# A change to a kernel

A Trainium2 kernel in raw Bass. Each change is traced through the code before it is run; then its result is given, and at the end why.

## The inputs

The reference program's inputs, by name, type and shape:

~~~text
x: float32 [32, 128, 128]
ctx_768: float32 [32, 77, 96]
mask_BxS2_bk0: bool [32, 77]
L0_xattn_Wq: float32 [128, 512]
L0_xattn_Wk: float32 [96, 512]
L0_xattn_Wv: float32 [96, 512]
L0_xattn_Wo: float32 [512, 128]
L0_xattn_bo: float32 [128]
L0_ffn_wg: float32 [128, 8]
L0_ffn_w1: float32 [8, 128, 512]
L0_ffn_b1: float32 [8, 512]
L0_ffn_w2: float32 [8, 512, 128]
L0_ffn_b2: float32 [8, 128]
L1_xattn_Wq: float32 [128, 1024]
L1_xattn_Wk: float32 [96, 1024]
L1_xattn_Wv: float32 [96, 1024]
L1_xattn_Wo: float32 [1024, 128]
L1_xattn_bo: float32 [128]
L1_ffn_router_w: float32 [128, 8]
L1_ffn_w_in: float32 [8, 128, 128]
L1_ffn_b_in: float32 [8, 128]
L1_ffn_w_out: float32 [8, 128, 128]
L1_ffn_b_out: float32 [8, 128]
L2_xattn_Wq: float32 [128, 128]
L2_xattn_bq: float32 [128]
L2_xattn_Wk: float32 [96, 128]
L2_xattn_bk: float32 [128]
L2_xattn_Wv: float32 [96, 128]
L2_xattn_bv: float32 [128]
L2_ffn_router_w: float32 [128, 8]
L2_ffn_router_b: float32 [8]
L2_ffn_w1: float32 [8, 128, 1024]
L2_ffn_w2: float32 [8, 512, 128]
L3_xattn_ln_x_g: float32 [96]
L3_xattn_ln_x_b: float32 [96]
L3_xattn_ln_l_g: float32 [128]
L3_xattn_ln_l_b: float32 [128]
L3_xattn_qn_g: float32 [64]
L3_xattn_kn_g: float32 [64]
L3_xattn_Wq: float32 [128, 128]
L3_xattn_Wkv: float32 [256, 96]
L3_xattn_Wlkv: float32 [256, 128]
L3_xattn_Wo: float32 [128, 128]
L3_xattn_bo: float32 [128]
L3_ffn_w_gate: int32 [384, 128]
L3_ffn_w_up: int32 [384, 128]
L3_ffn_w_down: int32 [128, 384]
~~~

## The kernel

This version passes the check below. Parts that the changes do not touch are left out, as marked.

~~~python
from contextlib import ExitStack
import concourse.bass as bass
from concourse import mybir
F32 = mybir.dt.float32
I32 = mybir.dt.int32
U8 = mybir.dt.uint8
U32 = mybir.dt.uint32
ALU = mybir.AluOpType
ACT = mybir.ActivationFunctionType
AX = mybir.AxisListType
ds = bass.ds
P = 128
NB = 32
D = 128
S2 = 77
DC = 96
HD = 64
NE = 8
G = 4
NG = NB // G
# ... lines 21 to 26 stand in the diff
FLT_MAX = 3.4028234663852886e38
BANK = 512
ENGINES = 4
LAST = 9
def at_least(eng, sem, value):
    if isinstance(value, int) and value <= 0:
        return
    eng.wait_ge(sem, value)
def within(n, low, high):
    return not isinstance(n, int) or low <= n < high
def steps(eng, step, total, head, tail, by=2):
    for n in range(head):
        step(n, n % by)
    with eng.Fori(head // by, (total - tail) // by) as i:
        for u in range(by):
            step(i * by + u, u)
    for n in range(total - tail, total):
        step(n, n % by)
class Stage:
    def __init__(self, sem):
# ... lines 47 to 53 left out
        self.xall = sem("xall")
        self.ctx = sem("ctx")
# ... lines 56 to 63 left out
        self.t_ps = sem("t_ps")
        self.t_sb = sem("t_sb")
# ... lines 66 to 101 left out
        self.w1 = sem("w1")
# ... lines 103 to 120 left out
class Loads:
    def __init__(self, sem):
        self.first = sem("first")
        self.ctx = sem("ctx")
# ... lines 125 to 137 left out
class Constants:
    def __init__(self, sem):
# ... lines 140 to 143 left out
        self.cleared = sem("cleared")
        self.slots = sem("slots")
def build(nc, t, out):
    with ExitStack() as ctx:
        def sb(name, shape, dt=F32):
            return ctx.enter_context(nc.sbuf_tensor("sb_" + name, shape, dt))
        X = sb("X", [P, NB, D])
        ctxT = sb("ctxT", [DC, NB * S2])
        ident = sb("ident", [P, P])
        raw = sb("raw", [P, 10752])
        work = sb("work", [P, 5600])
        score = sb("score", [P, 2, 16 * S2])
        fold = sb("fold", [P, 16 * P + 16 * D])
        foldT = fold[0:DC, 0:16 * P]
        foldV = fold[0:DC, 16 * P:]
        ctx_b = sb("ctx_b", [DC, 2, G * S2])
        xn = sb("xn", [P, G, D])
        xnT = sb("xnT", [P, 2, G * P])
# ... lines 162 to 171 left out
        xall = sb("xall", [P, NB * P])
        hid = sb("hid", [P, 2, 4, BANK])
        w1 = sb("w1", [P, 2, 1024])
# ... lines 175 to 189 left out
        gtop = sb("gtop", [P, 2, NB])
# ... lines 191 to 204 left out
        bank = [ctx.enter_context(nc.psum_tensor(f"bank{i}", [P, BANK], F32)) for i in range(8)]
        def sems(kind, prefix):
            return kind(lambda n: ctx.enter_context(nc.semaphore(f"{prefix}_{n}")))
        stage = [sems(Stage, "even"), sems(Stage, "odd")]
        passed = ctx.enter_context(nc.semaphore("passed"))
        phase_done = ctx.enter_context(nc.semaphore("phase_done"))
        loads = sems(Loads, "load")
        const = sems(Constants, "const")
        def phase_start(eng, k):
            if k > 0:
                eng.wait_ge(phase_done, ENGINES * k)
# ... lines 216 to 225 left out
        slots_x = nc.dram_tensor("slots_x", (SPARE + 2 * NB * P, D), F32, kind="Internal").ap()
        slots_y = nc.dram_tensor("slots_y", (SPARE, D), F32, kind="Internal").ap()
        def tile(n):
            return X[:, ds(n, 1), :].rearrange("p a d -> p (a d)")
# ... lines 230 to 238 left out
        def ln_rstd(pool, s, n, u, g):
            pool.wait_ge(s.mv, (n + 1) * g)
            pool.tensor_tensor(ve[:, u, 0:g], mv[:, u, 0:g, 1], epss[:, 0:g], ALU.add).then_inc(s.ve, 1)
            pool.wait_ge(s.ve, n + 1)
            pool.tensor_tensor(rstd[:, u, 0:g], ve[:, u, 0:g], mhalf[:, 0:g], ALU.pow).then_inc(s.rstd, 1)
        def ln_apply(dve, s, n, u, g, transposed):
            dve.wait_ge(s.rstd, n + 1)
            at_least(dve, transposed, n)
            for i in range(g):
                ins = dve.tensor_scalar(xn[:, i, :], tile(n * g + i), mv[:, u, i, 0:1],
                                        rstd[:, u, i:i + 1], ALU.subtract, ALU.mult)
            ins.then_inc(s.xn, 1)
        class Attention:
            def __init__(self, layer, phase, heads):
                self.layer, self.phase, self.heads = layer, phase, heads
                self.chunks = heads // 4
                self.load = (loads.attn0, loads.attn1)[layer]
                o = 0 if layer else 7168
                self.wqT = raw[0:HD, o:o + heads * D].rearrange("p (h d) -> p h d", h=heads)
                self.woh = raw[HD:P, o:o + heads * D].rearrange("p (h d) -> p h d", h=heads)
                o += heads * D
                self.wkT = raw[0:HD, o:o + heads * DC].rearrange("p (h d) -> p h d", h=heads)
                self.wvT = raw[HD:P, o:o + heads * DC].rearrange("p (h d) -> p h d", h=heads)
                self.bias = obias[:, layer, :]
# ... lines 263 to 269 stand in the diff
        def ring(a, kind, c):
            return bank[RING[(kind * a.chunks + c) % 3]]
        def ring_free(pe, a, n, kind, c):
            s, k = a.s, kind * a.chunks + c - 3
            back = 0
# ... lines 275 to 284 stand in the diff
            pe.wait_ge(const.ready, 3)
            for j in range(2 * a.chunks):
                if j >= 3:
                    pe.wait_ge(s.fold_sb, j - 2)
                for i in range(4):
                    h = 4 * (j % a.chunks) + i
                    lhs, rhs = (a.wkT, a.wqT) if j < a.chunks else (a.wvT, a.woh)
# ... lines 292 to 294 left out
            pe.wait_ge(s.fold_sb, 2 * a.chunks)
        def attn_fold_act(act, a):
            for j in range(2 * a.chunks):
                act.wait_ge(a.fold_s.fold_ps, j + 1)
                c = j % a.chunks
                dst = foldT if j < a.chunks else foldV
                nc.scalar.copy(dst[:, c * BANK:(c + 1) * BANK], bank[FOLD[a.layer][j % 3]][0:DC, :])\
                    .then_inc(a.fold_s.fold_sb, 1)
        def attn_pe(pe, a):
            s, C, W = a.s, a.chunks, 4 * S2
# ... lines 305 to 324 stand in the diff
                                  start=True, stop=True).then_inc(s.v_ps, 1)
                    pe.wait_ge(s.probs, n)
                    for c in range(C):
                        ring_free(pe, a, n, 2, c)
                        for i in range(4):
                            h = 4 * c + i
                            ins = pe.transpose(ring(a, 2, c)[0:S2, i * P:(i + 1) * P],
                                               score[:, 1 - u, h * S2:(h + 1) * S2], ident[:, :])
# ... lines 333 to 342 stand in the diff
                    pe.wait_ge(s.pt_sb, n * C)
                    at_least(pe, s.added, n - 1)
                    for h in range(a.heads):
# ... lines 346 to 366 stand in the diff
                        act.wait_ge(s.pt_ps, (n - 1) * C + c + 1)
                        nc.scalar.copy(probsT[:, c * BANK:(c + 1) * BANK], ring(a, 2, c)[0:S2, :]).then_inc(s.pt_sb, 1)
                if within(n, 0, NB):
                    for c in range(C):
# ... lines 371 to 377 stand in the diff
            phase_start(pool, a.phase)
            clear_last_phase(pool, a.phase)
            def fetch(n, u):
                at_least(pool, s.v_ps, (n - 1) * C)
                pool.tensor_copy(ctx_b[:, u, 0:S2], ctxT[:, ds(n * S2, S2)]).then_inc(s.ctx, 1)
            def gather(m, u):
                at_least(pool, s.second_added, m - 1)
                pool.tensor_copy(slot_now[:, u, :], slot_out[:, :].rearrange("p (k b) -> p k b", k=2)[:, :, ds(m, 1)]
# ... lines 386 to 391 left out
            pool.wait_ge(loads.ctx, 16)
# ... lines 393 to 399 left out
            def step(n, u):
                if within(n, 0, NB - 1):
                    ln_rstd(pool, s, n + 1, 1 - u, 1)
                    fetch(n + 1, 1 - u)
                if a.layer and within(n, 0, NB - 3):
                    gather(n + 3, 1 - u)
            steps(pool, step, NB + 1, 2, 5)
            phase_end(pool)
        def attn_dve(dve, a):
            s, C, H, W = a.s, a.chunks, a.heads, 4 * S2
            phase_start(dve, a.phase)
            dve.wait_ge(loads.first, 16)
            def arrive(m, u):
# ... lines 413 to 415 left out
                for k, added in enumerate((s.first_added, s.second_added)):
                    dve.scalar_tensor_tensor(out=tile(m), in0=arrived[:, u, k, :], scalar=gtop[:, k, ds(m, 1)],
                                             in1=tile(m), op0=ALU.mult, op1=ALU.add).then_inc(added, 1)
# ... lines 419 to 424 left out
            def step(n, u):
                if within(n, 1, NB + 1):
                    at_least(dve, s.y_ps, n - 1)
                    for c in range(C):
                        dve.wait_ge(s.v_ps, (n - 1) * C + c + 1)
                        dve.tensor_copy(vals[:, c * BANK:(c + 1) * BANK], ring(a, 1, c)[0:S2, :]).then_inc(s.v_sb, 1)
# ... lines 431 to 435 left out
                if within(n, 0, NB):
                    at_least(dve, s.pt_ps, (n - 1) * C)
                    for c in range(C):
                        dve.wait_ge(s.s_ps, n * C + c + 1)
                        dve.reduce_max(top[:, 4 * c:4 * c + 4], heads_of(bank[c][:, 0:W]), AX.X).then_inc(s.top, 1)
# ... lines 441 to 446 left out
                if within(n, 0, NB):
                    for c in range(C):
                        e = heads_of(score[:, u, c * W:(c + 1) * W])
                        dve.wait_ge(s.ex, n * C + c + 1)
                        dve.reduce_sum(tot[:, 4 * c:4 * c + 4], e, AX.X).then_inc(s.tot, 1)
# ... lines 452 to 455 left out
                    dve.tensor_tensor(e, e, rec[:, 0:H].unsqueeze(2).to_broadcast([P, H, S2]),
                                      ALU.mult).then_inc(s.probs, 1)
                if a.layer == 0 and isinstance(n, int) and n == 1:
                    dve.wait_ge(const.bias, 16 * 4)
                if within(n, 1, NB + 1):
                    dve.wait_ge(s.y_ps, n)
                    x = tile(n - 1)
                    dve.tensor_tensor(x, bank[7][:, 0:D], x, ALU.add).then_inc(s.added, 1)
                    dve.wait_ge(s.added, n)
                    dve.tensor_tensor(x, x, a.bias, ALU.add).then_inc(s.x, 1)
# ... lines 466 to 471 left out
        def attn2_pe(pe):
# ... lines 473 to 475 left out
            def step(n, u):
                if within(n, 0, NG):
# ... lines 478 to 482 left out
                    pe.wait_ge(s.ctx, n + 1)
# ... lines 484 to 488 left out
                    pe.matmul(bank[1][:, :], l2w[:, 0, :], xnT[:, 0, :], start=True, stop=True).then_inc(s.q_ps, 1)
# ... lines 490 to 519 left out
        def attn2_act(act):
# ... lines 521 to 523 left out
            def step(n, u):
                if within(n, 0, NG):
                    act.wait_ge(s.xt_ps, n + 1)
                    at_least(act, s.q_ps, n)
                    nc.scalar.copy(xnT[:, 0, :], bank[0][:, :]).then_inc(s.xt_sb, 1)
                    act.wait_ge(s.k_ps, n + 1)
                    at_least(act, s.s_ps, n)
                    nc.scalar.activation(k2, bank[2][:, 0:G * S2], ACT.Identity, bias=l2b[:, 1:2]).then_inc(s.k_sb, 1)
                    act.wait_ge(s.q_ps, n + 1)
                    nc.scalar.activation(q2, bank[1][:, :], ACT.Identity, bias=l2b[:, 0:1]).then_inc(s.q_sb, 1)
                if within(n, 1, NG + 1):
                    act.wait_ge(s.v_ps, n)
                    at_least(act, s.y_ps, n - 1)
                    nc.scalar.copy(v2, bank[3][0:S2, :]).then_inc(s.v_sb, 1)
                    act.wait_ge(s.pt_ps, n)
                    nc.scalar.copy(pT2, bank[5][0:S2, :]).then_inc(s.pt_sb, 1)
                if within(n, 0, NG):
                    act.wait_ge(s.shift, n + 1)
                    e = score[:, u, 0:G * S2]
                    nc.scalar.activation(e, e, ACT.Exp, scale=D ** -0.5).then_inc(s.ex, 1)
            steps(act, step, NG + 1, 2, 3)
            phase_end(act)
        def attn2_pool(pool):
# ... lines 547 to 549 left out
            def fetch(n, u):
                at_least(pool, s.v_ps, n - 1)
                pool.tensor_copy(ctx_b[:, u, :], ctxT[:, ds(n * G * S2, G * S2)]).then_inc(s.ctx, 1)
            fetch(0, 0)
            ln_rstd(pool, s, 0, 0, G)
            def step(n, u):
                if within(n, 0, NG - 1):
                    ln_rstd(pool, s, n + 1, 1 - u, G)
                    fetch(n + 1, 1 - u)
            steps(pool, step, NG + 1, 2, 3)
            phase_end(pool)
        def attn2_dve(dve):
# ... lines 562 to 566 left out
            def step(n, u):
# ... lines 568 to 570 left out
                if within(n, 0, NG):
# ... lines 572 to 574 left out
                    dve.reduce_max(top[:, 0:G], sc, AX.X).then_inc(s.top, 1)
# ... lines 576 to 580 left out
                if within(n, 0, NG):
                    dve.wait_ge(s.ex, n + 1)
                    dve.reduce_sum(tot[:, 0:G], e, AX.X).then_inc(s.tot, 1)
# ... lines 584 to 586 left out
                    dve.tensor_tensor(e, e, rec[:, 0:G].unsqueeze(2).to_broadcast([P, G, S2]),
                                      ALU.mult).then_inc(s.probs, 1)
# ... lines 589 to 609 left out
        def context_stats_dve(dve, s):
            dve.wait_ge(loads.ctxn, 32)
            with dve.Fori(0, NG) as n:
                for i in range(G):
                    dve.bn_stats(bnc[:, ds(n * G + i, 1), :].rearrange("p a k -> p (a k)"),
                                 ctxn[:, ds(n * G + i, 1), :].rearrange("p a c -> p (a c)")).then_inc(s.c_bn, 1)
# ... lines 616 to 618 left out
        def context_stats_pool(pool, s):
            pool.wait_ge(s.c_mv, NB)
            pool.tensor_scalar(vec, mvc[:, :, 1], EPS, None, ALU.add).then_inc(s.c_ve, 1)
# ... lines 622 to 654 left out
        def ctx3_act(act):
# ... lines 656 to 659 left out
            def step(n, u):
                if within(n, 0, NG):
                    act.wait_ge(s.xt_ps, n + 1)
                    at_least(act, s.qkv_ps, n - 1)
                    nc.scalar.activation(xnT[0:DC, u, 0:G * S2], bank[0][0:DC, 0:G * S2], ACT.Identity,
                                         bias=l3g[0:DC, 1:2], scale=l3g[0:DC, 0:1]).then_inc(s.xt_sb, 1)
                if within(n, 2, NG + 2):
                    act.wait_ge(s.kt_ps, n - 1)
                    nc.scalar.copy(kc[:, ds((n - 2) * G * S2, G * S2)], bank[5][:, 0:G * S2]).then_inc(s.kt_sb, 1)
                if within(n, 0, NG):
                    act.wait_ge(s.qkv_ps, n + 1)
                    at_least(act, s.ss, n)
                    for i in range(2):
                        nc.scalar.activation(sq[0:S2, i * 256:(i + 1) * 256].rearrange("p (b c) -> p b c", b=2),
                                             kv_view(0, 128, 1 + 2 * u + i), ACT.Square).then_inc(s.sq, 1)
                    for i in range(2):
                        nc.scalar.copy(vc[:, ds(n * G + 2 * i, 2), :], kv_view(128, 256, 1 + 2 * u + i))\
                            .then_inc(s.v_sb, 1)
# ... lines 678 to 706 left out
            def step(n, u):
                if within(n, 1, NG + 1):
                    dve.wait_ge(s.sr2, n)
                    dve.wait_ge(s.v_sb, 2 * n)
                    for i in range(2):
                        ins = dve.tensor_tensor(
                            qkn[0:S2, 1 - u, i * 256:(i + 1) * 256].rearrange("p (b h d) -> p b h d", b=2, h=2),
                            kv_view(0, 128, 3 - 2 * u + i).rearrange("p b (h d) -> p b h d", h=2),
                            sr2[0:S2, 4 * i:4 * i + 4].rearrange("p (b h) -> p b h", b=2).unsqueeze(3)
                            .to_broadcast([S2, 2, 2, HD]), ALU.mult)
                    ins.then_inc(s.qk, 1)
                if within(n, 0, NG - 1):
                    apply(n + 1, 1 - u)
                if within(n, 0, NG):
                    dve.wait_ge(s.sq, 2 * n + 2)
                    dve.reduce_sum(ss[0:S2, :], sq[0:S2, :].rearrange("p (h d) -> p h d", d=HD), AX.X)\
                       .then_inc(s.ss, 1)
                    dve.wait_ge(s.ss, n + 1)
                    dve.tensor_scalar(sr[0:S2, :], ss[0:S2, :], 1.0 / HD, RMS_EPS ** 2, ALU.mult, ALU.max)\
                       .then_inc(s.sr, 1)
# ... lines 727 to 742 left out
        def attn3_pe(pe):
# ... lines 744 to 746 left out
            def step(n, q):
# ... lines 748 to 768 left out
                if within(n, 1, N3 + 1):
                    pe.wait_ge(s.kt_sb, n)
                    pe.wait_ge(s.ctx, n)
# ... lines 772 to 784 left out
                if within(n, 2, N3 + 2):
# ... lines 786 to 793 left out
                    pe.wait_ge(s.xall, n - 1)
# ... lines 795 to 808 left out
        def attn3_act(act):
            s = s3
            phase_start(act, PH3X)
            def step(n, q):
# ... lines 813 to 846 left out
                if within(n, 2, N3 + 2):
                    act.wait_ge(s.o_ps, n - 1)
                    at_least(act, s.y_ps, n - 2)
                    nc.scalar.copy(oT3, bank[7][:, 0:2 * P]).then_inc(s.o_sb, 1)
            steps(act, step, N3 + 2, 4, 6, by=4)
            phase_end(act)
        def attn3_pool(pool):
# ... lines 854 to 864 left out
            def step(n, u):
                if within(n, 0, N3):
                    pool.wait_ge(s.sr, n + 1)
                    pool.tensor_tensor(sr2[:, :], sr[:, :], mhalf[:, 0:8], ALU.pow).then_inc(s.sr2, 1)
                if within(n, 0, N3 - 1):
                    rstds(n + 1, 1 - u)
                if within(n, 0, N3):
                    at_least(pool, s.s_ps, n - 1)
                    pool.tensor_copy(k3[:, u, :, 0:S2], kc[:, ds(n * g3 * S2, g3 * S2)]
                                     .rearrange("p (t j) -> p t j", t=2)).then_inc(s.ctx, 1)
                if within(n, 1, N3 + 1):
                    at_least(pool, s.o_ps, n - 2)
                    pool.tensor_copy(vcs[:, 1 - u, :, :], vc[:, ds((n - 1) * g3, g3), :]).then_inc(s.xall, 1)
            steps(pool, step, N3 + 1, 4, 3)
            phase_end(pool)
        def attn3_dve(dve):
# ... lines 881 to 889 left out
            def step(n, u):
                if within(n, 1, N3 + 1):
# ... lines 892 to 896 left out
                    for h in range(2):
                        dve.tensor_tensor(e[:, :, h, 0:S2], sbank(h)[:, :, 0:S2], mb, ALU.add).then_inc(s.m2, 1)
                        dve.reduce_max(ltop[:, :, h], sbank(h)[:, :, S2:KL], AX.X).then_inc(s.m3, 1)
                    dve.wait_ge(s.m2, n * 2)
                    dve.reduce_max(ctop, e[:, :, :, 0:S2], AX.X).then_inc(s.m3, 1)
# ... lines 902 to 910 left out
                if within(n, 0, N3):
                    dve.wait_ge(s.sq, n + 1)
                    dve.reduce_sum(ss[:, :], sq[:, :].rearrange("p (h d) -> p h d", d=HD), AX.X).then_inc(s.ss, 1)
                    dve.wait_ge(s.ss, n + 1)
                    dve.tensor_scalar(sr[:, :], ss[:, :], 1.0 / HD, RMS_EPS ** 2, ALU.mult, ALU.max).then_inc(s.sr, 1)
# ... lines 916 to 937 left out
                if within(n, 1, N3 + 1):
                    dve.wait_ge(s.ex, n)
                    et = e.rearrange("p t h j -> p (t h) j")
                    dve.reduce_sum(tot[:, 0:4], et, AX.X).then_inc(s.tot, 1)
# ... lines 942 to 944 left out
                    dve.tensor_tensor(et, et, rec[:, 0:4].unsqueeze(2).to_broadcast([P, 4, KL]),
                                      ALU.mult).then_inc(s.probs, 1)
# ... lines 947 to 980 left out
        def front_act(act, f):
            s = f.s
            def front(n, u):
                act.wait_ge(s.xt_ps, n + 1)
                if not f.sorted:
                    nc.scalar.copy(xall[:, ds(n * G * P, G * P)], bank[7 * u][:, :]).then_inc(s.xall, 1)
                if f.ranks:
                    at_least(act, s.l_ps, n - 1)
                nc.scalar.copy(xnT[:, u, :], bank[7 * u][:, :]).then_inc(s.xt_sb, 1)
                if f.sorted:
                    act.wait_ge(s.xn, n + 1)
                    nc.scalar.copy(tokens[:, ds(n * G, G), :], xn2[:, u, :, :]).then_inc(s.xall, 1)
# ... lines 993 to 998 left out
        def front_dve(dve, f):
# ... lines 1000 to 1012 left out
            def front(n, u):
# ... lines 1014 to 1017 left out
                if f.ranks and within(n, 1, NG + 1):
                    dve.wait_ge(s.l_ps, n)
                    dst = lg[:, ds((n - 1) * G, G), :]
                    src = bank[2 - u][:, 0:G * NE].rearrange("p (g e) -> p g e", g=G)
# ... lines 1022 to 1024 left out
                    else:
                        dve.tensor_copy(dst, src).then_inc(s.lg, 1)
# ... lines 1027 to 1038 left out
        def ffn_sp(sp, f, w1_of, w2_of, b1_of):
            s = f.s
            phase_start(sp, f.phase)
            def load(e, p, wait):
# ... lines 1043 to 1045 left out
                sp.dma_start(w1[:, p, 0:n], w1_of(e)).then_inc((s.w0, s.w1)[p], 16)
                sp.dma_start(w2[:, p, 0:f.chunks, :], w2_of(e)).then_inc((s.w0, s.w1)[p], 16)
                sp.dma_start(b1[:, p, 0:f.chunks], b1_of(e)).then_inc((s.w0, s.w1)[p], 16)
# ... lines 1049 to 1053 left out
        def ffn_pe(pe, f):
# ... lines 1055 to 1076 left out
            pe.wait_ge(s.xall, NG)
            pe.sem_inc(s.y_ps, 2)
            def expert(e, p, i):
                if f.experts == 1:
                    pe.wait_ge(s.w0, 1)
                else:
                    pe.wait_ge((s.w0, s.w1)[p], i * 48 + 48)
                def step(g, u):
                    it = e * NG + g
                    if within(g, 0, NG):
                        for c in range(C):
                            slot = chunk_at(f, u, c)
                            pe.wait_ge(s.h, it * C + c + 1)
                            for half in range(2 if f.gated else 1):
                                o = (half * C + c) * P
                                ins = pe.matmul(up_bank(f, slot, half)[:, :], w1[:, p, o:o + P],
                                                xall[:, ds(g * G * P, G * P)], start=True, stop=True)
                            ins.then_inc(s.up_ps, 1)
                    if within(g, 1, NG + 1):
                        pe.wait_ge(s.h, it * C + R)
                        pe.wait_ge(s.x, it)
                        for i in range(G):
                            for c in range(C):
                                ins = pe.matmul(bank[6 + (1 - u)][:, i * D:(i + 1) * D],
                                                hid[:, 1 - u, c, i * P:(i + 1) * P], w2[:, p, c, :],
                                                start=(c == 0), stop=(c == C - 1))
                        ins.then_inc(s.y_ps, 1)
# ... lines 1104 to 1106 left out
        def ffn_act(act, f):
# ... lines 1108 to 1110 left out
            if f.biased:
                def bias(n, u):
                    act.wait_ge(s.gt_ps, n + 1)
                    at_least(act, s.bb_ps, n)
                    nc.scalar.copy(gT[:, :], bank[5][0:NE, :]).then_inc(s.gt_sb, 1)
# ... lines 1116 to 1118 left out
            def expert(e, p, i):
                if f.experts > 1:
                    act.wait_ge((s.w0, s.w1)[p], i * 48 + 48)
                def step(g, u):
                    it = e * NG + g
                    act.wait_ge(s.y_ps, it + 1)
                    for c in range(C):
                        src = up_bank(f, chunk_at(f, u, c))[:, :]
                        act.wait_ge(s.up_ps, it * C + c + 1)
                        if f.gated:
                            act.wait_ge(s.h, it * C + c - 1 + R)
                            nc.scalar.activation(silu[:, c % 2 if C % 2 == 0 else (u + c) % 2, :], src,
                                                 ACT.Silu).then_inc(s.act, 1)
                        elif f.biased:
                            nc.scalar.activation(hid[:, u, c, :], src, f.func, bias=b1[:, p, c:c + 1])\
                                .then_inc(s.h, 1)
# ... lines 1135 to 1143 left out
        def softmax_and_choice(dve, f):
            s = f.s
            done = [0]
            def link(ins):
                done[0] += 1
                ins.then_inc(s.gate_step, 1)
                dve.wait_ge(s.gate_step, done[0])
# ... lines 1151 to 1154 left out
            src = lg[:, :, :]
# ... lines 1156 to 1202 left out
        b2all = work[:, 0:NE * D]
        xin = score[:, :, 0:BANK]
        yout = silu
        second = hid[:, :, :, :].rearrange("p a b c -> p (a b c)")
        tokens = xall[:, :].rearrange("p (b d) -> p b d", d=D)
        def sorted_front_pe(pe, f):
            s = f.s
            phase_start(pe, f.phase)
# ... lines 1211 to 1215 left out
            pe.wait_ge(const.ready, 3)
            pe.matmul(bank[3][:, :], upper[:, :], flat, start=True, stop=True)
            pe.matmul(bank[4][:, :], ones[:, :], flat, start=True, stop=True).then_inc(s.cnt_ps, 1)
        def sorted_front_act(act, f):
            s = f.s
            phase_start(act, f.phase)
            front_act(act, f)
        def sorted_front_pool(pool, f):
            s = f.s
            phase_start(pool, f.phase)
            clear_last_phase(pool, f.phase)
            front_pool(pool, f)
            pool.iota(iota_i[:, 0:NT], [[P, NT]], base=0, channel_multiplier=0).then_inc(s.counts, 1)
            if f.layer == 0:
                pool.iota(iota_i[:, 40:104], [[P, 2 * NB]], base=SPARE, channel_multiplier=1).then_inc(s.counts, 1)
# ... lines 1231 to 1237 stand in the diff
                    pool.indirect_dma_start(slots_x, bass.IndirectOffsetOnAxis(ap=slot_in[:, c:c + 1], axis=0),
                                            tokens[:, b, :], None).then_inc(loads.scattered, 16)
        def all_stored(pool, f, out0, out1):
            s = f.s
            pool.wait_ge(loads.scattered, 16 * f.scatters)
            pool.wait_ge(s.out0, 16 * out0)
            pool.wait_ge(s.out1, 16 * out1)
        def gather2(pool, g):
            for b in range(g * G, (g + 1) * G):
                pool.indirect_dma_start(tokens[:, b, :], None, slots_y,
                                        bass.IndirectOffsetOnAxis(ap=slot_out[:, b:b + 1], axis=0))\
                    .then_inc(loads.gathered[b // 8], 16)
        def sorted_front_dve(dve, f):
            s = f.s
            phase_start(dve, f.phase)
            dve.wait_ge(f.load, 16 * f.loads)
            front_dve(dve, f)
            link, done = softmax_and_choice(dve, f)
            per_e = pref[:, :].rearrange("p (e n) -> p e n", e=NE)
            def places():
                dve.wait_ge(s.cnt_ps, 1)
                link(dve.tensor_tensor_scan(pref[:, :], first[:, :], bank[4][:, :], 0.0, ALU.mult, ALU.add))
                if f.layer == 2:
# ... lines 1261 to 1267 left out
                    link(dve.reduce_sum(base, c3, AX.X))
                    link(dve.tensor_scalar(base, base, float(P), None, ALU.mult))
                    link(dve.tensor_tensor_scan(tiles_of, ones[:, 0:NE], base, 0.0, ALU.mult, ALU.add))
# ... lines 1271 to 1282 left out
                link(dve.tensor_tensor(pref[:, :], pref[:, :], bank[3][:, :], ALU.add))
            by_choice = flat.rearrange("p (e n) -> p n e", e=NE)
            places()
            if f.layer == 0:
                link(dve.tensor_tensor(gtmp[:, :], gtop[:, 0, :], gtop[:, 1, :], ALU.add))
                link(dve.reciprocal(gtmp[:, :], gtmp[:, :]))
                link(dve.tensor_tensor(gtop[:, :, :], gtop[:, :, :],
                                       gtmp[:, :].unsqueeze(1).to_broadcast([P, 2, NB]), ALU.mult))
                kept = lg[:, :, :].rearrange("p b e -> p (b e)")
                link(dve.tensor_tensor(slot_all, pref[:, :], flat, ALU.mult))
                link(dve.reduce_sum(slot_f, slot_all.rearrange("p (e n) -> p n e", e=NE), AX.X))
                link(dve.tensor_scalar(keep, slot_f, float(CAP), None, ALU.is_le))
                link(dve.tensor_tensor(gtop[:, :, :].rearrange("p k b -> p (k b)"),
                                       gtop[:, :, :].rearrange("p k b -> p (k b)"), keep, ALU.mult))
            link(dve.tensor_tensor(per_e, per_e, base.unsqueeze(2).to_broadcast([P, NE, 2 * NB]), ALU.add))
            link(dve.tensor_tensor(flat, flat, pref[:, :], ALU.mult))
            link(dve.reduce_sum(slot_f, by_choice, AX.X))
            link(dve.tensor_scalar(slot_f, slot_f, 1.0, None, ALU.subtract))
            if f.layer == 0:
                link(dve.tensor_tensor(slot_f, slot_f, keep, ALU.mult))
                link(dve.tensor_tensor(slot_g, spare, keep, ALU.mult))
                link(dve.tensor_tensor(slot_g, spare, slot_g, ALU.subtract))
                link(dve.tensor_tensor(slot_g, slot_f, slot_g, ALU.add))
# ... lines 1306 to 1308 left out
                link(dve.tensor_copy(slot_out[:, 0:NB], slot_f[:, 0:NB]))
                link(dve.tensor_copy(slot_in[:, 0:NB], slot_f[:, 0:NB]))
            assert done[0] == SLOTTED[f.layer], done[0]
        SLOTTED = {0: 38, 2: 30}
        compare = xin_free = score[:, 1, 512:512 + NE * NT]
        slot_all = score[:, 1, 512:1024]
        def back2_dve(dve):
# ... lines 1316 to 1324 stand in the diff
        def parity_out(s, j):
            return (s.out0, s.out1)[j % 2]
        def sorted0_sp(sp, f):
            s = f.s
            phase_start(sp, f.phase)
            sp.dma_start(b2all.rearrange("p (e d) -> p e d", e=NE), t["L0_b2"].partition_broadcast(P)).then_inc(f.load, 16)
            def weights(e, p):
                w = (s.w0, s.w1)[p]
                sp.dma_start(w1[:, p, 0:4 * P], row(t["L0_w1"], e)).then_inc(w, 16)
                sp.dma_start(w2[:, p, :, :], expert_w2(t["L0_w2"], e)).then_inc(w, 16)
                sp.dma_start(b1[:, p, :], row(t["L0_b1"], e)).then_inc(w, 16)
            def load(m, j):
# ... lines 1337 to 1342 stand in the diff
            load(0, 0)
            load(1, 1)
            def step(m, j):
                if within(m, 0, N0 - 2):
                    sp.wait_ge(s.in_ps, m + 1)
                    load(m + 2, j)
                if within(m, 2, N0 + 2):
                    sp.wait_ge(s.y_sb, m - 1)
                    sp.dma_start(slots_y[ds((m - 2) * BANK, BANK), :].rearrange("(t p) d -> p t d", p=P),
                                 yout[:, j % 2, :].rearrange("p (t d) -> p t d", d=D)).then_inc(parity_out(s, j), 16)
                if j % 2 == 1 and within(m, 3, N0 - 2):
                    weights((m + 1) // 2 if isinstance(m, int) else (m - j) // 2 + (j + 1) // 2,
                            ((j + 1) // 2) % 2)
            steps(sp, step, N0 + 2, 4, 6, by=4)
        def sorted0_pe(pe, f):
# ... lines 1358 to 1367 left out
            def step(n, j):
                u = j % 2
                if within(n, 0, N0):
                    p = j // 2
                    pe.wait_ge((s.w0, s.w1)[p], 12 * (n - j) + 48)
                    pe.wait_ge(s.in_sb, n + 1)
                    for c in range(4):
                        at_least(pe, s.h, 4 * (n - 1) + c + 1)
                        pe.matmul(bank[1 + c][:, :], w1[:, p, c * P:(c + 1) * P], xnT[:, u, :], start=True, stop=True)\
                          .then_inc(s.up_ps, 1)
                if within(n, 0, N0 - 1):
                    turn(n + 1, j + 1)
                if within(n, 1, N0 + 1):
                    p = ((j - 1) % 4) // 2
                    pe.wait_ge(s.h, 4 * n)
                    at_least(pe, s.y_sb, n - 2)
                    for i in range(4):
                        for c in range(4):
                            ins = pe.matmul(bank[6 - u][:, i * D:(i + 1) * D], hid[:, 1 - u, c, i * P:(i + 1) * P],
                                            w2[:, p, c, :], start=(c == 0), stop=(c == 3))
                    ins.then_inc(s.y_ps, 1)
# ... lines 1389 to 1392 left out
        def sorted0_act(act, f):
# ... lines 1394 to 1396 left out
            def turn(m, j):
                act.wait_ge(s.in_ps, m + 1)
                at_least(act, s.up_ps, 4 * (m - 1))
                nc.scalar.copy(xnT[:, j % 2, :], bank[0][:, :]).then_inc(s.in_sb, 1)
            turn(0, 0)
            def step(n, j):
                act.wait_ge((s.w0, s.w1)[j // 2], 12 * (n - j) + 48)
                at_least(act, s.y_ps, n - 1)
                for c in range(4):
                    act.wait_ge(s.up_ps, 4 * n + c + 1)
                    nc.scalar.activation(hid[:, j % 2, c, :], bank[1 + c][:, :], ACT.Relu,
                                         bias=b1[:, j // 2, c:c + 1]).then_inc(s.h, 1)
                if within(n, 0, N0 - 1):
                    turn(n + 1, j + 1)
# ... lines 1411 to 1419 left out
            def step(m, j):
                dve.wait_ge(s.y_ps, m + 1)
                at_least(dve, parity_out(s, j), 8 * (m - j % 2))
                e = m // 2 if isinstance(m, int) else (m - j) // 2 + j // 2
                dve.tensor_tensor(yout[:, j % 2, :].rearrange("p (t d) -> p t d", d=D),
                                  bank[5 + j % 2][:, :].rearrange("p (t d) -> p t d", d=D),
                                  b2all[:, ds(e * D, D)].unsqueeze(1).to_broadcast([P, 4, D]), ALU.add)\
                   .then_inc(s.y_sb, 1)
            steps(dve, step, N0, 4, 4, by=4)
            phase_end(dve)
        def sorted2_sp(sp, f):
# ... lines 1431 to 1433 left out
            def load(m, u):
                sp.dma_start(xin[:, u, 0:D], slots_x[ds(m * P, P), :]).then_inc(parity_in(s, u), 16)
            load(0, 0)
            load(1, 1)
            def step(m, u):
                if within(m, 0, NT - 2):
                    sp.wait_ge(s.in_ps, m + 1)
                    load(m + 2, u)
                if within(m, 2, NT + 2):
                    sp.wait_ge(s.y_sb, m - 1)
                    sp.dma_start(slots_y[ds((m - 2) * P, P), :], yout[:, u, 0:D]).then_inc(parity_out(s, u), 16)
# ... lines 1445 to 1486 left out
        def sorted2_act(act, f):
            s = f.s
            sorted_front_act(act, f)
            def turn(m, u):
                act.wait_ge(s.in_ps, m + 1)
                at_least(act, s.up_ps, m - 1)
                nc.scalar.copy(xnT[:, u, 0:P], bank[0][:, u * P:(u + 1) * P]).then_inc(s.in_sb, 1)
            turn(0, 0)
            def step(n, u):
                if within(n, 0, NT):
                    act.wait_ge(s.up_ps, n + 1)
                    at_least(act, s.h, n - 1)
                    nc.scalar.activation(hid[:, u, 2, :], bank[1 + 2 * u][:, :], ACT.Silu).then_inc(s.act, 1)
                if within(n, 0, NT - 1):
                    turn(n + 1, 1 - u)
                if within(n, 1, NT + 1):
                    act.wait_ge(s.ht_ps, n)
                    at_least(act, s.y_ps, n - 2)
                    nc.scalar.copy(hid[:, 1 - u, 1, :], bank[5][:, :]).then_inc(s.ht_sb, 1)
# ... lines 1506 to 1516 left out
            def step(n, u):
                if within(n, 0, NT):
                    dve.wait_ge(s.act, n + 1)
                    at_least(dve, s.ht_ps, n - 1)
                    dve.tensor_tensor(hid[:, u, 0, :], bank[2 + 2 * u][:, :], hid[:, u, 2, :], ALU.mult)\
                       .then_inc(s.h, 1)
                if within(n, 2, NT + 2):
                    dve.wait_ge(s.y_ps, n - 1)
                    at_least(dve, parity_out(s, u), 8 * (n - 2 - u))
                    dve.tensor_copy(yout[:, u, 0:D], bank[6 + u][:, 0:D]).then_inc(s.y_sb, 1)
            steps(dve, step, NT + 2, 4, 3)
            phase_end(dve)
        def ffn_dve(dve, f):
# ... lines 1530 to 1532 left out
            if f.layer == 3:
                w1i, w2i = lay3.w1i, lay3.w2i
                dve.tensor_scalar(w1[:, 0, 0:768], w1i, 1.0 / 127.0, None, ALU.mult)
                dve.tensor_scalar(w2[:, 0, 0:3, :], w2i, 1.0 / 127.0, None, ALU.mult).then_inc(s.w0, 1)
# ... lines 1537 to 1580 left out
        ffn = [Ffn(0, 1, NE, 4, ACT.Relu, False, 2, True, True),
# ... lines 1582 to 1589 left out
        def expert_w2(ap, e):
            return ap[ds(e, 1)].rearrange("a p c d -> (a p) c d")
        def small():
            sp = nc.sync
            for i in range(3):
                q = f"L{i}_"
                sp.dma_start(obias[:, i, :], t[q + "bo"].partition_broadcast(P)).then_inc(const.bias, 16)
            for i in range(2):
                sp.dma_start(wr[:, i, :], t[f"L{i}_wr"]).then_inc(ffn[i].load, 16)
                sp.dma_start(b2[:, i, :], t[f"L{i}_b2"]).then_inc(ffn[i].load, 16)
# ... lines 1600 to 1614 left out
            sp.dma_start(l3bo[:, :], t["L3_bo"].partition_broadcast(P)).then_inc(const.bias, 16)
        block = ctx.enter_context(nc.Block())
        @block.sync
        def _(sp):
            sp.dma_start(X[:, 0:FIRST, :], t["x"][0:FIRST].rearrange("b s d -> s b d")).then_inc(loads.first, 16)
            for a in attn:
                q = f"L{a.layer}_"
                sp.dma_start(a.wqT, t[q + "wqT"]).then_inc(a.load, 16)
                sp.dma_start(a.wkT, t[q + "wkT"]).then_inc(a.load, 16)
                sp.dma_start(a.wvT, t[q + "wvT"]).then_inc(a.load, 16)
                sp.dma_start(a.woh, t[q + "wo"]).then_inc(a.load, 16)
                if a.layer == 0:
                    sp.dma_start(ctxT[:, :], t["ctxT"]).then_inc(loads.ctx, 16)
# ... lines 1628 to 1636 stand in the diff
              .then_inc(loads.ffn2, 16)
            sp.dma_start(fold[:, :].rearrange("p (e c d) -> p e c d", e=NE, c=4), t["L2_w2"].rearrange("e p c d -> p e c d"))\
              .then_inc(loads.ffn2, 16)
            LAST > 3 and ffn_sp(sp, ffn[1], lambda e: row(t["L1_w1"], e), lambda e: expert_w2(t["L1_w2"], e),
                   lambda e: row(t["L1_b1"], e))
            phase_start(sp, min(LAST, ffn[2].phase))
            sp.dma_start(ctxn, t["ctx"].rearrange("b s c -> s b c")).then_inc(loads.ctxn, 16)
            sp.dma_start(mask8[:, :], t["mask"].partition_broadcast(P)).then_inc(loads.ctxn, 16)
# ... lines 1645 to 1654 stand in the diff
                seqs = slice(q * NB // 4, (q + 1) * NB // 4)
                sp.dma_start(out[seqs].rearrange("b s d -> s b d"), X[:, seqs, :]).then_inc(loads.out, 16)
# ... lines 1657 to 1663 stand in the diff
            pool.memset(first[:, :], 1.0).then_inc(const.zero, 1)
            pool.memset(ident[:, :], 0.0).then_inc(const.zero, 1)
            pool.wait_ge(const.zero, 5)
            pool.affine_select(out=ident[:, :], in_=ident[:, :], compare_op=ALU.not_equal, fill=1.0, base=0,
                               pattern=[[-1, P]], channel_multiplier=1).then_inc(const.ready, 1)
            pool.affine_select(out=upper[:, :], in_=ones[:, :], compare_op=ALU.is_ge, fill=0.0, base=0,
                               pattern=[[1, P]], channel_multiplier=-1).then_inc(const.ready, 1)
            pool.memset(first[:, :].rearrange("p (e n) -> p e n", e=NE)[:, :, 0:1], 0.0).then_inc(const.ready, 1)
            for e in range(NE):
                pool.memset(order[:, e:e + 1], float(NE - e)).then_inc(const.order, 1)
            LAST > 0 and attn_pool(pool, attn[0])
            LAST > 1 and sorted0_pool(pool, ffn[0])
            LAST > 2 and attn_pool(pool, attn[1])
            LAST > 3 and ffn_pool(pool, ffn[1])
            LAST > 4 and attn2_pool(pool)
            LAST > 5 and sorted2_pool(pool, ffn[2])
            LAST > 6 and ctx3_pool(pool)
            LAST > 7 and attn3_pool(pool)
            LAST > 8 and ffn_pool(pool, ffn[3])
        @block.scalar
        def _(act):
            LAST > 0 and attn_act(act, attn[0])
            LAST > 1 and sorted0_act(act, ffn[0])
            LAST > 2 and attn_act(act, attn[1])
            LAST > 3 and ffn_act(act, ffn[1])
            LAST > 4 and attn2_act(act)
            LAST > 5 and sorted2_act(act, ffn[2])
            LAST > 6 and ctx3_act(act)
            LAST > 7 and attn3_act(act)
            LAST > 8 and ffn_act(act, ffn[3])
        @block.vector
        def _(dve):
            dve.wait_ge(const.ready, 3)
            dve.wait_ge(const.order, NE)
            LAST > 0 and attn_dve(dve, attn[0])
            LAST > 1 and sorted0_dve(dve, ffn[0])
# ... lines 1700 to 1718 left out
def kernel(**inputs):
# ... lines 1720 to 1723 left out
    def heads(w):
# ... lines 1725 to 1762 left out
~~~

## The check

Each version is built for the chip and then run in the instruction-level simulator with its race detector on. The run must end, and the outputs must be finite and agree with the reference within bounds. A version can fail by a data race, a semaphore race, a deadlock, NaN or inf, wrong values, a read of memory that it has not written, or a refusal by the build. The simulator fills memory that was never written with NaN and refuses most reads of bytes that still belong to an earlier tile.

## Change 1, to the kernel above

~~~diff
--- before.py
+++ after.py
@@ -21,6 +21,7 @@
 CAP = 2 * NB * P // NE
 NT = NB + NE - 1
 SPARE = NE * CAP
+FILLS = SPARE // (16 * P)
 FIRST = 2
 EPS = 1e-5
 RMS_EPS = 1e-8
@@ -263,7 +264,18 @@
                 self.fold_s = stage[(0, 1)[layer]]
                 self.s = stage[phase % 2]
         FOLD = ((4, 5, 6), (5, 6, 7))
-        keys = work[:, 0:1232]
+        hidden = hid[:, :, :, :].rearrange("p a b c -> p (a b c)")
+        key_pairs = (hidden[:, 0:2 * 16 * S2], xall[:, 1024:1024 + 2 * 16 * S2])
+        def keys(a, q):
+            return key_pairs[q][:, 0:2 * a.heads * S2].rearrange("p (t h j) -> p t h j", t=2, h=a.heads)
+        def key_products(pe, a, first_seq, dst, h):
+            for i in range(2):
+                ins = pe.matmul(dst[:, 2 * i * S2:2 * (i + 1) * S2], foldT[:, (h + i) * P:(h + i + 1) * P],
+                                ctxT[:, ds(first_seq * S2, 2 * S2)], start=True, stop=True)
+            ins.then_inc(a.s.t_ps, 1)
+        def copy_keys(act, a, q, src, h):
+            nc.scalar.copy(keys(a, q)[:, :, h:h + 2, :].rearrange("p t h j -> p h t j"),
+                           src[:, 0:4 * S2].rearrange("p (h t j) -> p h t j", h=2, t=2)).then_inc(a.s.t_sb, 1)
         vals = work[0:S2, 1232:3280]
         probsT = work[0:S2, 3280:5328]
         RING = (4, 5, 6)
@@ -275,10 +287,10 @@
             if k < 0:
                 k, back = k + 3 * a.chunks, 1
             was, c0 = k // a.chunks, k % a.chunks
-            if was == 0 and not within(n, 0, NB):
+            if was == 0 and not within(n, 0, NB - 2):
                 return at_least(pe, s.pt_sb, (n - 1) * a.chunks)
             done = (s.t_sb, s.v_sb, s.pt_sb)[was]
-            at_least(pe, done, (n - back - (1 if was else 0)) * a.chunks + c0 + 1)
+            at_least(pe, done, (n - back + (-1 if was else 2)) * a.chunks + c0 + 1)
         def attn_fold_pe(pe, a):
             s = a.fold_s
             pe.wait_ge(a.load, 16 * 4)
@@ -305,20 +317,23 @@
             phase_start(pe, a.phase)
             if a.layer == 0:
                 attn_fold_pe(pe, a)
-            def step(n, u):
+            pe.wait_ge(loads.ctx, 16)
+            for c in range(2 * C):
+                at_least(pe, s.t_sb, c - 2)
+                key_products(pe, a, 0, bank[RING[c % 3]], 2 * c)
+            pe.wait_ge(s.t_sb, 2 * C)
+            def step(n, j):
+                u, q = j % 2, j // 2
                 if within(n, 0, NB):
                     pe.wait_ge(s.xn, n + 1)
                     at_least(pe, s.shift, (n - 1) * C + 1)
                     pe.transpose(bank[0][:, 384:512], xn[:, 0, :], ident[:, :]).then_inc(s.xt_ps, 1)
-                    pe.wait_ge(s.ctx, n + 1)
+                if within(n, 0, NB - 2):
                     for c in range(C):
                         ring_free(pe, a, n, 0, c)
-                        for i in range(4):
-                            h = 4 * c + i
-                            ins = pe.matmul(ring(a, 0, c)[:, i * S2:(i + 1) * S2], foldT[:, h * P:(h + 1) * P],
-                                            ctx_b[:, u, 0:S2], start=True, stop=True)
-                        ins.then_inc(s.t_ps, 1)
+                        key_products(pe, a, n + 2 - u, ring(a, 0, c), u * a.heads // 2 + 2 * c)
                 if within(n, 1, NB + 1):
+                    pe.wait_ge(s.ctx, n)
                     for c in range(C):
                         ring_free(pe, a, n, 1, c)
                         pe.matmul(ring(a, 1, c)[0:S2, :], ctx_b[:, 1 - u, 0:S2], foldV[:, c * BANK:(c + 1) * BANK],
@@ -333,10 +348,11 @@
                         ins.then_inc(s.pt_ps, 1)
                 if within(n, 0, NB):
                     pe.wait_ge(s.xt_sb, n + 1)
+                    pe.wait_ge(s.t_sb, (n - u + 2) * C)
                     for c in range(C):
-                        pe.wait_ge(s.t_sb, n * C + c + 1)
                         at_least(pe, s.shift, (n - 1) * C + c + 1)
-                        pe.matmul(bank[c][:, 0:W], xnT[:, 0, 0:P], keys[:, c * W:(c + 1) * W],
+                        pe.matmul(bank[c][:, 0:W], xnT[:, 0, 0:P],
+                                  keys(a, q)[:, u, 4 * c:4 * c + 4, :].rearrange("p h j -> p (h j)"),
                                   start=True, stop=True).then_inc(s.s_ps, 1)
                 if within(n, 1, NB + 1):
                     pe.wait_ge(s.v_sb, n * C)
@@ -346,21 +362,26 @@
                         ins = pe.matmul(bank[7][:, 0:D], probsT[:, h * P:(h + 1) * P], vals[:, h * D:(h + 1) * D],
                                         start=(h == 0), stop=(h == a.heads - 1))
                     ins.then_inc(s.y_ps, 1)
-            steps(pe, step, NB + 1, 2, 3)
+            steps(pe, step, NB + 1, 4, 5, by=4)
             phase_end(pe)
         def attn_act(act, a):
             s, C, W = a.s, a.chunks, 4 * S2
             phase_start(act, a.phase)
             if a.layer == 0:
                 attn_fold_act(act, a)
-            def step(n, u):
+            for c in range(2 * C):
+                act.wait_ge(s.t_ps, c + 1)
+                copy_keys(act, a, 0, bank[RING[c % 3]], 2 * c)
+            def step(n, j):
+                u, q = j % 2, j // 2
                 if within(n, 0, NB):
                     act.wait_ge(s.xt_ps, n + 1)
                     at_least(act, s.s_ps, n * C)
                     nc.scalar.copy(xnT[:, 0, 0:P], bank[0][:, 384:512]).then_inc(s.xt_sb, 1)
+                if within(n, 0, NB - 2):
                     for c in range(C):
-                        act.wait_ge(s.t_ps, n * C + c + 1)
-                        nc.scalar.copy(keys[:, c * W:(c + 1) * W], ring(a, 0, c)[:, 0:W]).then_inc(s.t_sb, 1)
+                        act.wait_ge(s.t_ps, (n + 2) * C + c + 1)
+                        copy_keys(act, a, 1 - q, ring(a, 0, c), u * a.heads // 2 + 2 * c)
                 if within(n, 1, NB + 1):
                     at_least(act, s.y_ps, n - 1)
                     for c in range(C):
@@ -371,7 +392,7 @@
                         act.wait_ge(s.shift, n * C + c + 1)
                         e = score[:, u, c * W:(c + 1) * W]
                         nc.scalar.activation(e, e, ACT.Exp, scale=HD ** -0.5).then_inc(s.ex, 1)
-            steps(act, step, NB + 1, 2, 3)
+            steps(act, step, NB + 1, 4, 5, by=4)
             phase_end(act)
         def attn_pool(pool, a):
             s, C, W = a.s, a.chunks, 4 * S2
@@ -1231,7 +1252,7 @@
                 pool.iota(iota_i[:, 104:112], [[CAP, NE]], base=0, channel_multiplier=0).then_inc(s.counts, 1)
             pool.wait_ge(s.gate_step, SLOTTED[f.layer])
             pool.wait_ge(s.xall, NG)
-            pool.wait_ge(const.slots, 16 * (SPARE // (NB * P)))
+            pool.wait_ge(const.slots, 16 * FILLS)
             for k in range(f.ranks):
                 for b in range(NB):
                     c = k * NB + b
@@ -1316,9 +1337,9 @@
             for q in range(4):
                 before = 16 * NB if q < 2 else 0
                 dve.wait_ge(loads.gathered[q], before + 16 * 8)
-                with dve.Fori(q * 8, q * 8 + 8) as b:
-                    dve.scalar_tensor_tensor(out=tile(b), in0=xall[:, ds(b * D, D)], scalar=gtop[:, 0, ds(b, 1)],
-                                             in1=tile(b), op0=ALU.mult, op1=ALU.add)
+                for b in range(q * 8, q * 8 + 8):
+                    dve.scalar_tensor_tensor(out=X[:, b, :], in0=tokens[:, b, :], scalar=gtop[:, 0, b:b + 1],
+                                             in1=X[:, b, :], op0=ALU.mult, op1=ALU.add)
         N0 = SPARE // BANK
         def parity_in(s, j):
             return (s.in0, s.in1)[j % 2]
@@ -1337,6 +1358,7 @@
                 sp.dma_start(xin[:, j % 2, :].rearrange("p (t d) -> p t d", d=D),
                              slots_x[ds(m * BANK, BANK), :].rearrange("(t p) d -> p t d", p=P))\
                   .then_inc(parity_in(s, j), 16)
+            sp.wait_ge(const.slots, 16 * FILLS)
             weights(0, 0)
             weights(1, 1)
             sp.wait_ge(loads.scattered, 16 * f.scatters)
@@ -1628,9 +1650,9 @@
                     sp.dma_start(X[:, FIRST:, :], t["x"][FIRST:].rearrange("b s d -> s b d")).then_inc(loads.x, 16)
                     small()
             sp.wait_ge(const.cleared, 1)
-            for i in range(SPARE // (NB * P)):
-                sp.dma_start(slots_x[i * NB * P:(i + 1) * NB * P, :].rearrange("(p r) d -> p (r d)", p=P), xall[:, :])\
-                  .then_inc(const.slots, 16)
+            for i in range(FILLS):
+                sp.dma_start(slots_x[i * 16 * P:(i + 1) * 16 * P, :].rearrange("(p r) d -> p (r d)", p=P),
+                             w1[:, :, :].rearrange("p a b -> p (a b)")).then_inc(const.slots, 16)
             LAST > 1 and sorted0_sp(sp, ffn[0])
             phase_start(sp, min(LAST, ffn[1].phase))
             sp.dma_start(w1all.rearrange("p (e n) -> p e n", e=NE), t["L2_w1"].rearrange("e p n -> p e n"))\
@@ -1645,10 +1667,7 @@
             sp.dma_start(lay3.w1i, t["L3_w1"]).then_inc(loads.ffn3, 16)
             sp.dma_start(lay3.w2i, t["L3_w2"]).then_inc(loads.ffn3, 16)
             LAST > 5 and sorted2_sp(sp, ffn[2])
-            if LAST < 9:
-                phase_start(sp, LAST)
-            else:
-                phase_start(sp, 8)
+            phase_start(sp, ffn[3].phase)
             for q in range(4):
                 if LAST == 9:
                     sp.wait_ge(ffn[3].s.x, 2 + (q + 1) * NG // 4)
@@ -1657,7 +1676,7 @@
             sp.wait_ge(loads.out, 16 * 4)
         @block.gpsimd
         def _(pool):
-            pool.memset(xall[:, :], 0.0).then_inc(const.cleared, 1)
+            pool.memset(w1[:, :, :], 0.0).then_inc(const.cleared, 1)
             pool.memset(mhalf[:, :], -0.5).then_inc(const.zero, 1)
             pool.memset(ones[:, :], 1.0).then_inc(const.zero, 1)
             pool.memset(epss[:, :], EPS).then_inc(const.zero, 1)
~~~

### Trace

1. Hunks in order.
 - `FILLS = SPARE // (16 * P)`: a constant.
 - `keys` moves from `work[:, 0:1232]` to two buffers, `hidden[:, 0:2464]` (over `hid`) and `xall[:, 1024:3488]`. `key_products` and `copy_keys` are added, with `t_ps` and `t_sb`.
 - `ring_free`: new limit NB - 2 and new counts for `t_sb`; banks 4, 5, 6.
 - `attn_pe`: a prologue of 2C key groups, then C groups per step for sequences two ahead. The `ctx` wait moves, the `t_sb` wait changes, unroll is 4.
 - `attn_act`: matching prologue and copies.
 - `const.slots` waits use FILLS.
 - `back2_dve`: Fori becomes a Python loop.
 - `sorted0_sp`: a wait on `const.slots`.
 - The zero fill of `slots_x` reads `w1` instead of `xall`, and the memset moves to `w1`.
 - The output stage uses `phase_start(sp, ffn[3].phase)`.

2. Zero fill. CAP = 2·32·128/8 = 1024, SPARE = 8192, FILLS = 4. Each DMA moves 2048 rows of 128, which is [128, 2048]; `w1` is [P, 2, 1024], also 2048 per partition. Four increments of 16 give 64, and both printed waits ask for 64. The pool memset precedes `cleared`, which SP awaits. `weights(0, 0)` overwrites `w1` only after `sp.wait_ge(const.slots, 16 * FILLS)`. Closed.

3. `back2_dve`. `tokens[:, b, :]` is `xall[:, b*D:(b+1)*D]`, and `X[:, b, :]` is `tile(b)`. The same eight blocks follow the same `gathered[q]` wait. Closed.

4. Loop and index arithmetic. `steps(..., NB + 1, 4, 5, by=4)` runs n = 0..3, a Fori over 1..6 (n = 4..27), then 28..32. In the Fori `within` is true, and 27 < 30 holds. Key groups: n = 0 handles sequence 2 with heads from 0; n = 1 gives `n + 2 - u` = 2 with heads from heads/2. Each step covers 2C heads = heads/2, so two steps cover one pair. n = 29 finishes sequences 30 and 31. The last needed sequence is 31. Closed.

5. Shapes. Each product writes 2·77 = 154 columns, two make 308, inside a 512-column bank. The bank layout is (h t j); the copy's destination is `p t h j` rearranged to `p h t j`. The axes agree. The two products of a group use disjoint columns and each is a complete group, so `start=True` twice loses nothing. TensorE reads `keys` from SBUF, and ScalarE may read PSUM and write SBUF. Closed.

6. Can ACT overwrite keys still being read? At n = 2 (q = 1) it writes buffer 0, read by the score matmuls of n = 0 and 1. ACT first does `at_least(act, s.s_ps, n * C)` = 2C, covering both. PE at n = 2 waits `t_sb` (2 - 0 + 2)C = 4C, which is prologue plus steps 0 and 1. At n = 31 it waits 32C, and the total is 2C + 30C. Closed, without deadlock.

7. `ctx_b`. Only the V product reads it now; at step n it waits `pe.wait_ge(s.ctx, n)`, covering sequence n-1. `fetch` still waits for `v_ps` (n-1)C before reusing a half. `ctxT` is read by PE after `loads.ctx`. Closed. Whether another buffer, such as `arrived`, lies over columns 1024..3487 of `xall` stands in lines left out.

8. Ring banks in steady state. At step n, the key copy of chunk c0 brings `t_sb` to (n+2)C + c0 + 1, which is the new formula with `back` 0. For V and PT the count at step n is (n-1)C + c0 + 1, which `-1` gives. For n = 30..32 without key groups, `pt_sb` (n-1)C is awaited; PE already awaited `v_sb` (n-1)C in step n-1. Closed.

9. Ring banks in the first steps. Take C = 4 (16 heads, the size `work` and `fold` are cut for). The prologue ends with `pe.wait_ge(s.t_sb, 2 * C)` = 8.
 Step 0 writes four key groups: c = 0 in bank 4, c = 1 in 5, c = 2 in 6, and c = 3 in bank 4 again. For c = 3, k = 0, so it waits `t_sb` 9. Steps V and PT do not run at n = 0. The ACT copies of these groups raise `t_sb` to 9, 10, 11, 12.

10. What then holds PE at n = 1, c = 0, writing bank 4? k = 0 - 3 = -3, so k becomes 9, `back` is 1, `was` is 2, c0 is 1. The value is (1 - 1 - 1)·4 + 2 = -2, and `at_least` returns without a wait. c = 1 gives -1 and c = 2 gives 0, again no waits. The formula assumes PT groups in step 0, which has none; the actual last users are step 0's key groups, needing `t_sb` 12, 10 and 11.

11. Does another wait cover it? The old score loop had `pe.wait_ge(s.t_sb, n * C + c + 1)`, so old step 0 ended with all its key copies finished. The new one is `pe.wait_ge(s.t_sb, (n - u + 2) * C)` = 8 at n = 0, satisfied by the prologue. `xt_sb` 1 is posted by ACT before its key copies of step 0, and `xt_sb` 2 is awaited only after the key writes of step 1.

12. Two waits remain before those writes: `s.shift` 1 and `s.xn` 2. `shift` 1 follows the first score matmul of step 0, which waits for `t_sb` 8 and `xt_sb` 1, not for the copies that bring `t_sb` to 10, 11 and 12. `xn` 2 comes from DVE's `ln_apply`, whose printed waits are `rstd` (pool) and a transpose count of 1. An ordering could come only if DVE issued it after its wait on `s.ex`, since ACT's Exp follows the key copies. The call is in lines left out. Lines 441 to 446 sit between two blocks of the same condition `within(n, 0, NB)`, which points to a block with another condition before the `ex` wait, but that does not settle it.

13. Consequence if nothing orders it. ACT reads bank 4 for chunk c = 3, and banks 5 and 6 for c = 1 and 2, while PE may write the same columns in step 1. The Trainium skill's PSUM page says a TensorE write and a ScalarE read on one bank and quadrant at once is a collision, raised as an error rather than arbitrated. From n = 2 on, (2-2)·4 + 2 = 2 is a real wait on `pt_sb`, whose copies follow the key copies on ACT. The gap is confined to n = 1, and with C = 2 it is the same (values 0 and -1).

14. Output stage: `ffn[3].phase` stands for phase 8, counted from 0 by the order of the engine lists, with the later `s.x` waits kept. Nothing found.

15. Weighing: counts, shapes, key buffers and the zero fill close. The unordered reuse of ring banks in step 1 of attention is the one fault met, early in the run, with finite timing between ACT and PE. It depends only on where the hidden `ln_apply` call stands. The forecast is a data race on a PSUM ring bank.

Verdict before the run: it fails with a data race (chance of passing: 25 in 100).

### Result

The version failed with a data race.

~~~text
PsumBankConflict: PSUM bank conflict (core 0): PE WRITE(bank4) and the earlier Activation READ(bank4) both use PSUM bank 4, partitions 0-31, and nothing orders them: the earlier instruction is Activation instruction #10 and engine PE is only synchronized with Activation instructions through #9.
Prior Instruction I-1476 : ACT TensorCopy wait:S[even_t_ps]>=5 out=[dt.float32@sb_xall_set+1024:[[4096, 128], [77, 2], [616, 2], [1, 77]]] in=[dt.float32@bank4_set:[[512, 128], [1, 308]]]  update:S[even_t_sb]++1
Current Instruction I-7336 :  PE Matmult out=[dt.float32@bank4_set:[[512, 128], [1, 154]]] in=[dt.float32@sb_ctxT_set+154:[[2464, 96], [1, 154]], dt.float32@sb_fold_set+512:[[4096, 96], [1, 128]]] start_tensor_calc=True stop_tensor_calc=True tile_size=(128, 128) tile_position=(0, 0) 
~~~

## Trying a fix

Steps 10 to 13 found this fault. In the message `bank4` is written for sequence 2, head 4: step 1, c = 0, with C = 2. Activation #10, behind `even_t_ps` 5, is step 0's first key copy. PE must await `t_sb` 3C before step 1's key groups.

~~~diff
--- before.py
+++ after.py
@@ -330,4 +330,5 @@
                     pe.transpose(bank[0][:, 384:512], xn[:, 0, :], ident[:, :]).then_inc(s.xt_ps, 1)
                 if within(n, 0, NB - 2):
+                    pe.wait_ge(s.t_sb, (n + 2) * C)
                     for c in range(C):
                         ring_free(pe, a, n, 0, c)
~~~

At step 1 the wait asks for 3C, the prologue's 2C copies plus all C of step 0, so every ring bank is read before PE writes it. At step 0 it asks for 2C, already met. Later it asks only for copies of groups that PE issued in earlier steps, and ACT needs nothing from the current key groups for them, so no deadlock is expected. The main risk is a hidden overlap in `xall` or `hid` that the first fault masked, most likely in layer 1. Chance of passing: 77 in 100.

The patched version passed the check.

By the added wait, no step 1 key group starts before step 0's key copies have finished, and the check then reports no conflict; the patched version was not run on a chip. It cures the fault. From step 2 PE has already awaited the same count before a later ring write of the preceding step, so order is added at step 1 alone. For C = 2, c = 0 needs 5 but awaits 6, one copy more than its bank requires. The overlap feared in layer 1 did not appear.

## Why change 1 failed

The deciding rule, in the message and the Trainium skill's PSUM page, is one engine at a time per bank and quadrant. That page describes a PE write that overlaps an ACT read as an error, mostly with wrong data read, so the failing version is unsafe on a chip whenever the two overlap. Before the change, the per-chunk `t_sb` wait of step 0's score loop protected the reuse of these banks in step 1.

The trace in hindsight. The forecast was right. Steps 10 and 11 decided it, and both hold: the non-positive count and the lost score-loop wait. Steps 9 to 11 took C = 4 as an assumption; the reported phase has C = 2, where c = 0 needs `t_sb` 5. Step 13's "values 0 and -1" for C = 2 recounts correctly; at n = 2, c = 0 the wait there is `v_sb` 2, its `pt_sb` 2 being the C = 4 case.

Step 12 left open, on left-out lines, whether `xn` 2 orders the copies. The message settles it: PE's order ends one ACT instruction short of the first copy. Step 7's doubt about columns of `xall` rests on lines left out; the patched version keeps those columns and passed, so the check met no fault there.

To carry over. When a prologue takes over the first work of a shared PSUM ring and a consumer's wait is loosened, compute the release count for the first steps by hand: a value of 0 or less is safe only if the bank had no earlier reader or another wait already covers that reader, not merely because the formula names a group which never ran.
